# A change to a kernel

A Trainium2 kernel in Tile for eight cores. Each change is traced through the code before it is run; then its result is given, and at the end why.

## The inputs

From the reference program:

~~~python
kernel_name = 'mk_prb_d2_jaxref_r8_27717a'
~~~

The reference program's inputs, by name, type and shape, before any split over the cores:

~~~text
L0_attn_h: bfloat16 [32, 256, 128]
L0_attn_Wl: bfloat16 [128, 128]
L0_attn_Wr: bfloat16 [128, 128]
L0_attn_att_l: bfloat16 [1, 16]
L0_attn_att_r: bfloat16 [1, 16]
L0_attn_Wf: bfloat16 [128, 128]
L0_attn_ln_gamma: bfloat16 [128]
L0_attn_ln_beta: bfloat16 [128]
L0_ffn_w_gate: bfloat16 [352, 128]
L0_ffn_w_up: bfloat16 [352, 128]
L0_ffn_w_down: bfloat16 [128, 352]
L1_attn_Wqkv_w: bfloat16 [384, 128]
L1_attn_Wqkv_b: bfloat16 [384]
L1_attn_out_w: bfloat16 [128, 128]
L1_attn_out_b: bfloat16 [128]
L1_attn_distance_decay: bfloat16 [1]
L1_ffn_wg: bfloat16 [8, 128]
L1_ffn_bg: bfloat16 [8]
L1_ffn_Wgate: bfloat16 [8, 512, 128]
L1_ffn_Wup: bfloat16 [8, 512, 128]
L1_ffn_Wdown: bfloat16 [8, 128, 512]
~~~

## The kernel

This version passes the check below. Parts that the changes do not touch are left out, as marked.

~~~python
import contextlib
import ml_dtypes
import numpy as np
import concourse.bass as bass
from concourse import mybir
from concourse.dve_ops import TENSOR_TENSOR_REDUCE_MULT_MAX
F32 = mybir.dt.float32
BF16 = mybir.dt.bfloat16
I32 = mybir.dt.int32
ALU = mybir.AluOpType
ACT = mybir.ActivationFunctionType
AX = mybir.AxisListType
BIG = float(1.5 * 2.0**22)
SCALE = float(8.0**-0.5)
CAP = float(64.0 * 8.0**0.5)
def input_shard_spec():
    return {"L0_attn_h": (("core_a", "core_b", "hbm"), None, None)}
def kernel(tc, ins, outs):
    nc = tc.nc
    out = outs[0]
    V, S, G, T = nc.vector, nc.scalar, nc.gpsimd, nc.tensor
# ... lines 22 to 33 stand in the diff
    cf[:, 257] = pp_
    for g in range(4):
# ... lines 36 to 41 stand in the diff
    dr = np.zeros((2, 512), np.float32)
    dr[:, 256:384] = 128 - np.arange(128)
    dr[:, 384:512] = np.arange(128)
    cb_d = nc.inline_tensor(cb.astype(bf), name="c_cb")
    cf_d = nc.inline_tensor(cf, name="c_cf")
    hm_d = nc.inline_tensor(hm, name="c_hm")
    dr_d = nc.inline_tensor(dr, name="c_dr")
    with contextlib.ExitStack() as es:
# ... lines 50 to 64 stand in the diff
        for gi, nm in enumerate(["L0_ffn_w_gate", "L0_ffn_w_up"]):
            w = ins[nm]
            nc.scalar.dma_start(
                out=wall[:, gi * 384 : gi * 384 + 256].rearrange("p (c d) -> p c d", c=2),
                in_=w[0:256, :].rearrange("(c p) d -> p c d", p=128),
# ... lines 70 to 78 stand in the diff
        nc.sync.dma_start(out=wsm[:, 0, :], in_=ins["L0_attn_Wr"][:, :])
        nc.sync.dma_start(out=wsm[:, 1, :], in_=ins["L0_attn_Wf"][:, :])
        attr = cst.tile([128, 16], BF16, name="attr")
        nc.sync.dma_start(out=attr[:], in_=ins["L0_attn_att_r"][0, :].partition_broadcast(128))
        hmt = cst.tile([8, 128], F32, name="hmt")
        nc.sync.dma_start(out=hmt[:], in_=hm_d[:])
        gam = cst.tile([128, 128], BF16, name="gam")
        nc.sync.dma_start(out=gam[:], in_=ins["L0_attn_ln_gamma"][:].partition_broadcast(128))
        bet = cst.tile([128, 128], BF16, name="bet")
        nc.sync.dma_start(out=bet[:], in_=ins["L0_attn_ln_beta"][:].partition_broadcast(128))
        nc.sync.dma_start(out=wsm[:, 2:5, :], in_=ins["L1_attn_Wqkv_w"][:, :].rearrange("(c p) d -> p c d", p=128))
        nc.sync.dma_start(out=wsm[:, 5, :], in_=ins["L1_attn_out_w"][:, :])
        wgn = cst.tile([8, 128], BF16, name="wgn")
        nc.sync.dma_start(out=wgn[:], in_=ins["L1_ffn_wg"][:, :])
        ddb = cst.tile([128, 1], BF16, name="ddb")
        nc.sync.dma_start(out=ddb[:], in_=ins["L1_attn_distance_decay"][:].partition_broadcast(128))
        drt = cst.tile([2, 512], F32, name="drt")
        nc.sync.dma_start(out=drt[:], in_=dr_d[:])
        rows = cst.tile([2, 520], BF16, name="rows")
        nc.sync.dma_start(out=rows[:, 0:384], in_=ins["L1_attn_Wqkv_b"][:].partition_broadcast(2))
        nc.sync.dma_start(out=rows[:, 384:512], in_=ins["L1_attn_out_b"][:].partition_broadcast(2))
        nc.sync.dma_start(out=rows[:, 512:520], in_=ins["L1_ffn_bg"][:].partition_broadcast(2))
        moew = cst.tile([128, 2, 8, 4, 128], BF16, tag="ov", name="moew")
        moed = cst.tile([128, 8, 512], BF16, name="moed")
        for e in range(8):
# ... lines 104 to 109 stand in the diff
        G.memset(onesb[:], 1.0)
        mhalf = cst.tile([128, 8], F32, name="mhalf")
        G.memset(mhalf[:], -0.5)
        def layernorm(dst, src, js):
            n = len(js)
            st = wk.tile([128, 8, 6], F32, name="st")
            mv = wk.tile([128, 8, 2], F32, name="mv")
            for k, j in enumerate(js):
                V.bn_stats(out=st[:, k, :], in_=src[:, j, :])
                V.bn_aggr(out=mv[:, k, :], in_=st[:, k, :])
            rs = wk.tile([128, 8], F32, name="rs")
            G.tensor_scalar(out=rs[:, 0:n], in0=mv[:, 0:n, 1], scalar1=1e-5, scalar2=None, op0=ALU.add)
            G.tensor_tensor(out=rs[:, 0:n], in0=rs[:, 0:n], in1=mhalf[:, 0:n], op=ALU.pow)
            for k, j in enumerate(js):
                V.tensor_scalar(
                    out=dst[:, j, :], in0=src[:, j, :], scalar1=mv[:, k, 0:1], scalar2=rs[:, k : k + 1],
                    op0=ALU.subtract, op1=ALU.mult,
                )
        def quant_neg(dst, src, nb, shrink=0.0, pool_mul=False):
            am = wk.tile([128, 70], F32, tag="q_am", name="q_am")[:, 0:nb]
            inv = wk.tile([128, 70], F32, tag="q_inv", name="q_inv")[:, 0:nb]
            s3 = src.rearrange("p (b i) -> p b i", i=16)
            d3 = dst.rearrange("p (b i) -> p b i", i=16)
            V.tensor_reduce(out=am, in_=s3, axis=AX.X, op=ALU.max, apply_absolute_value=True)
            V.tensor_scalar(out=am, in0=am, scalar1=(1.0 + shrink) / 6.0, scalar2=1e-12, op0=ALU.mult, op1=ALU.max)
            V.reciprocal(out=inv, in_=am)
            r = wk.tile([128, 704], F32, tag="q_r", name="q_r")[:, 0 : nb * 16]
            r3 = r.rearrange("p (b i) -> p b i", i=16)
            (G if pool_mul else V).tensor_tensor(out=r3, in0=s3, in1=inv.unsqueeze(2).to_broadcast([128, nb, 16]), op=ALU.mult)
            m = wk.tile([128, 704], F32, tag="q_m", name="q_m")[:, 0 : nb * 16]
            S.activation(m, r, ACT.Abs, scale=float(2.0**22 - 4))
# ... lines 141 to 150 stand in the diff
                T.transpose(pt[:, k * 128 : (k + 1) * 128], src[:, hf * 4 + k, :], idf)
# ... lines 152 to 158 stand in the diff
            sl = slice(hf * 4, hf * 4 + 4)
            quant_neg(xq[:, sl, :].rearrange("p a b -> p (a b)"), xn[:, sl, :].rearrange("p a b -> p (a b)"), 32)
        wguT = cst.tile([128, 2, 384], F32, name="wguT")
        for gi in range(2):
            pt = tf()
            for c in range(3):
                T.transpose(pt[:, c * 128 : (c + 1) * 128], wq[:, (gi * 3 + c) * 128 : (gi * 3 + c + 1) * 128], idf)
            S.copy(out=wguT[:, gi, :], in_=pt[:, 0:384])
        wdT = cst.tile([128, 3, 128], F32, name="wdT")
        pt = tf()
        for c in range(3):
            n = 128 if c < 2 else 96
            T.transpose(pt[:n, c * 128 : (c + 1) * 128], wq[:, 768 + c * 128 : 768 + c * 128 + n], idf)
            S.copy(out=wdT[:n, c, :], in_=pt[:n, c * 128 : (c + 1) * 128])
        tr4(xqT, xq, 0)
        tr4(xqT, xq, 1)
        wT = cst.tile([128, 6, 128], BF16, name="wT")
        pt = tb()
        for i in range(6):
            T.transpose(pt[:, i * 128 : (i + 1) * 128], wsm[:, i, :], idb)
        S.copy(out=wT[:].rearrange("p a b -> p (a b)"), in_=pt[:, 0:768])
        wrf = cst.tile([128, 2, 128], F32, name="wrf")
        S.copy(out=wrf[:], in_=wT[:, 0:2, :])
        wgT = cst.tile([128, 8], BF16, name="wgT")
        pt = tb()
        T.transpose(pt[:, 0:8], wgn[:], cbt[0:8, 0:8])
# ... lines 185 to 191 stand in the diff
                pf = po_.tile([128, 512], F32, tag="o", name="psc")
                for k in range(4):
                    T.matmul(pf[:, k * 128 : (k + 1) * 128], lhsT=xnT[:, hf * 4 + k, :], rhs=wrf[:, 0, :], start=True, stop=True)
                S.copy(out=fr[:, hf * 4 : hf * 4 + 4, :].rearrange("p a b -> p (a b)"), in_=pf[:])
            lk = cst.tile([128, 8, 128], F32, name="lk", tag="xq")
            V.scalar_tensor_tensor(out=lk[:], in0=fr[:], scalar=0.01, in1=fr[:], op0=ALU.mult, op1=ALU.max)
            lk4 = lk[:].rearrange("p j (h d) -> p (j h) d", d=16)
            G.tensor_tensor(out=lk4, in0=lk4, in1=attr[:].unsqueeze(1).to_broadcast([128, 64, 16]), op=ALU.mult)
            sr = cst.tile([128, 8, 8], F32, name="sr")
            V.tensor_reduce(out=sr[:].rearrange("p a b -> p (a b)"), in_=lk4, axis=AX.X, op=ALU.add)
            srk = cst.tile([128, 2, 4, 8], F32, name="srk")
            V.tensor_copy(out=srk[:], in_=sr[:].rearrange("p (b k) h -> p k b h", k=2))
            psr = po_.tile([128, 512], F32, tag="o", name="psc")
            for k in range(2):
                T.transpose(psr[0:32, k * 128 : (k + 1) * 128], srk[:, k, :, :].rearrange("p b h -> p (b h)"), idf)
            nmx = cst.tile([32, 1], F32, name="nmx")
            V.tensor_reduce(out=nmx[:], in_=psr[0:32, 0:256], axis=AX.X, op=ALU.max, negate=True)
            pT = cst.tile([32, 256], F32, name="pT")
            sm = cst.tile([32, 1], F32, name="sm")
            S.activation(pT[:], psr[0:32, 0:256], ACT.Exp, bias=nmx[:], accum_out=sm[:])
            V.reciprocal(out=sm[:], in_=sm[:])
            V.tensor_scalar(out=pT[:], in0=pT[:], scalar1=sm[:], scalar2=None, op0=ALU.mult)
            pp = po_.tile([128, 512], F32, tag="o", name="psc")
            for k in range(2):
                T.transpose(pp[:, k * 32 : (k + 1) * 32], pT[:, k * 128 : (k + 1) * 128], cft[0:32, 0:32])
            p0 = cst.tile([128, 64], F32, name="p0")
            V.tensor_copy(out=p0[:], in_=pp[:, 0:64])
            pr = po_.tile([128, 512], F32, tag="o", name="psc")
            for b in range(4):
                for k in range(2):
                    T.matmul(
                        pr[0:8, b * 128 : (b + 1) * 128], lhsT=p0[:, k * 32 + b * 8 : k * 32 + b * 8 + 8],
# ... lines 224 to 226 left out
            V.tensor_tensor(
                out=rm[:], in0=pr[0:8, :].rearrange("p (b e) -> p b e", b=4), in1=hmt[:].unsqueeze(1).to_broadcast([8, 4, 128]),
                op=ALU.mult,
            )
            pc = po_.tile([128, 512], F32, tag="o", name="psc")
            for b in range(4):
                T.matmul(pc[:, b * 128 : (b + 1) * 128], lhsT=rm[:, b, :], rhs=ones[0:8, :], start=True, stop=True)
            ctxB = cst.tile([128, 512], F32, name="ctxB")
            S.copy(out=ctxB[:], in_=pc[:])
            pfh = po_.tile([128, 512], F32, tag="o", name="psc")
            for b in range(4):
                T.matmul(pfh[:, b * 128 : (b + 1) * 128], lhsT=ctxB[:, b * 128 : (b + 1) * 128], rhs=wrf[:, 1, :], start=True, stop=True)
            V.tensor_tensor(
                out=y[:].rearrange("p (b k) d -> p b k d", k=2), in0=xn[:].rearrange("p (b k) d -> p b k d", k=2),
                in1=pfh[:].rearrange("p (b d) -> p b d", b=4).unsqueeze(2).to_broadcast([128, 4, 2, 128]), op=ALU.add,
            )
            layernorm(y, y, range(8))
            G.tensor_tensor(out=y[:], in0=y[:], in1=gam[:].unsqueeze(1).to_broadcast([128, 8, 128]), op=ALU.mult)
            G.tensor_tensor(out=y[:], in0=y[:], in1=bet[:].unsqueeze(1).to_broadcast([128, 8, 128]), op=ALU.add)
            G.tensor_tensor(out=y[:], in0=y[:], in1=xb[:], op=ALU.add)
        nad = cst.tile([128, 1], F32, name="nad")
        V.tensor_scalar(out=nad[:], in0=ddb[:], scalar1=-1.0, scalar2=None, op0=ALU.mult)
        V.tensor_tensor(out=nad[:], in0=nad[:], in1=ddb[:], op=ALU.min)
        dec = cst.tile([128, 130], F32, name="dec")
        S.activation(dec[:], cft[:, 128:258], ACT.Exp, scale=nad[:])
        drw = cst.tile([2, 512], F32, name="drw", tag="drw")
        S.activation(drw[:], drt[:], ACT.Exp, scale=nad[0:2, :])
        dh = cst.tile([2, 512], BF16, name="dh")
        V.tensor_copy(out=dh[:], in_=drw[:])
        V.tensor_tensor(out=drw[:], in0=drw[:], in1=dh[:], op=ALU.subtract)
        V.tensor_scalar(out=drw[:], in0=drw[:], scalar1=cft[0:2, 263:264], scalar2=None, op0=ALU.mult)
        brow = cst.tile([2, 512], BF16, name="brow")
        V.scalar_tensor_tensor(out=brow[:], in0=dh[:], scalar=cft[0:2, 262:263], in1=drw[:], op0=ALU.mult, op1=ALU.add)
        x1 = [cst.tile([128, 2, 128], F32, name=f"x1_{b}") for b in range(4)]
        hhs, hqs, hqTs = {}, {}, {}
        def ffn_up(b):
            pg, pu = two(), two()
            hh = hhs[b] = wk.tile([128, 2, 352], F32, name="hh")
            for k in range(2):
                T.matmul(pg[k][:, 0:352], lhsT=xqT[:, 2 * b + k, :], rhs=wguT[:, 0, 0:352], start=True, stop=True)
                S.activation(hh[:, k, :], pg[k][:, 0:352], ACT.Silu)
            for k in range(2):
                T.matmul(pu[k][:, 0:352], lhsT=xqT[:, 2 * b + k, :], rhs=wguT[:, 1, 0:352], start=True, stop=True)
                V.tensor_tensor(out=hh[:, k, :], in0=hh[:, k, :], in1=pu[k][:, 0:352], op=ALU.mult)
        def ffn_q(b):
            hqs[b] = wk.tile([128, 704], F32, name="hq")
            quant_neg(hqs[b][:], hhs[b][:].rearrange("p k n -> p (k n)"), 44)
        def ffn_down(b):
            hq = hqs[b]
            ph = two()
            hqT = wk.tile([128, 2, 384], F32, name="hqT")
            for k in range(2):
                for c in range(3):
                    n = 128 if c < 2 else 96
                    T.transpose(ph[k][:n, c * 128 : (c + 1) * 128], hq[:, k * 352 + c * 128 : k * 352 + c * 128 + n], idf)
                S.copy(out=hqT[:, k, 0:256], in_=ph[k][:, 0:256])
                S.copy(out=hqT[0:96, k, 256:384], in_=ph[k][0:96, 256:384])
            hqTs[b] = hqT
        def ffn_out(b):
            hqT = hqTs[b]
            po = tf()
            for k in range(2):
                for c in range(3):
                    n = 128 if c < 2 else 96
                    T.matmul(
                        po[:, k * 128 : (k + 1) * 128], lhsT=hqT[:n, k, c * 128 : (c + 1) * 128], rhs=wdT[:n, c, :],
                        start=(c == 0), stop=(c == 2),
                    )
# ... lines 295 to 301 stand in the diff
        for b in range(4):
# ... lines 303 to 315 stand in the diff
            V.tensor_tensor(out=hl[:, 3, :, :], in0=zw[:], in1=hl[:, 1, :, :], op=ALU.subtract)
        def flip(b):
            hl = hls[b]
            pt = tb()
            for s in range(4):
                for k in range(2):
# ... lines 322 to 328 stand in the diff
            pq = two()
            x_ = X[b] = wk.tile([128, 4, 512], BF16, name="X")
            for qk in range(2):
                o = pq[qk]
                T.matmul(o, lhsT=wT[:, 2 + qk, :], rhs=xT[:, 0:2, :].rearrange("p a b -> p (a b)"), start=True, stop=False)
                T.matmul(o, lhsT=wT[:, 2 + qk, :], rhs=xT[:, 2:4, :].rearrange("p a b -> p (a b)"), start=False, stop=False)
                T.matmul(o, lhsT=rows[:, qk * 128 : (qk + 1) * 128], rhs=brow[:], start=False, stop=True)
                S.copy(out=x_[:, 2 * qk, :], in_=o)
                V.tensor_tensor(out=x_[:, 2 * qk + 1, :], in0=o, in1=x_[:, 2 * qk, :], op=ALU.subtract)
            for g in range(4):
                for c, (q0, k0) in enumerate(((0, 2), (1, 2), (0, 3), (1, 3))):
                    nc.sync.dma_start(
                        out=stk[b][c:128:4, g, :, :, :].rearrange("p a w s -> p a (w s)"),
                        in_=x_[32 * g : 32 * g + 32, q0 : k0 + 1 : k0 - q0, :],
                    )
            pv = tf()
            for k in range(2):
                o = pv[:, k * 128 : (k + 1) * 128]
                T.matmul(o, lhsT=xT[:, 0, k * 128 : (k + 1) * 128], rhs=wT[:, 4, :], start=True, stop=False)
                T.matmul(o, lhsT=onesb[:, 0:128], rhs=rows[0:1, 256:384], start=False, stop=True)
                o = pv[:, 256 + k * 8 : 264 + k * 8]
                T.matmul(o, lhsT=xT[:, 0, k * 128 : (k + 1) * 128], rhs=wgT[:], start=True, stop=False)
                T.matmul(o, lhsT=xT[:, 2, k * 128 : (k + 1) * 128], rhs=wgT[:], start=False, stop=False)
# ... lines 352 to 357 stand in the diff
            for n, (ch, off) in enumerate(((0, 0), (0, 1), (1, 0), (1, 1))):
                oc = ch ^ off
                for i2 in range(2):
                    rs_ = slice(64 * q + 32 * i2, 64 * q + 32 * i2 + 32)
                    T.matmul(
                        p_[i2][:, ch * 256 + oc * 128 : ch * 256 + oc * 128 + 128],
                        lhsT=st_[rs_, g, 1 - qside, off, ch * 128 : ch * 128 + 128],
                        rhs=st_[rs_, g, qside, off, oc * 128 : oc * 128 + 128],
                        start=(n == 0), stop=True, skip_group_check=True,
                    )
            return p_
        def m_true(b):
            mcol = wk.tile([128, 2, 4, 32], F32, name="mcol")
            V.memset(mcol[:], 0.0)
            moff = wk.tile([128, 2, 4, 4], F32, name="moff")
            for g in range(4):
                for q in range(2):
                    p_ = products(b, g, q, 1)
                    for i2 in range(2):
                        i = 2 * q + i2
                        for ch in range(2):
                            junk = wk.tile([128, 128], F32, name="junk")
                            V.custom_op(
                                TENSOR_TENSOR_REDUCE_MULT_MAX, out=junk[:], in0=p_[i2][:, ch * 384 : ch * 384 + 128], in1=dec[:, 0:128],
                                s0=-3.0e38, s1=1.0, accum_out=mcol[:, ch, i, g : g + 1],
                            )
                        v5 = p_[i2].rearrange("p (x s) -> p x s", x=4)[:, 1:3, :]
                        V.tensor_reduce(out=moff[:, :, i, g], in_=v5, axis=AX.X, op=ALU.max)
            V.tensor_tensor(out=mcol[:, :, :, 0:4], in0=mcol[:, :, :, 0:4], in1=moff[:], op=ALU.max)
# ... lines 387 to 393 stand in the diff
            qk = wk.tile([128, 256], BF16, name="qkd")
# ... lines 395 to 408 stand in the diff
                        for ch in range(2):
                            T.matmul(
# ... lines 411 to 428 stand in the diff
                    P = w3.tile([128, 2, 256], BF16, name="P", tag="P")
# ... lines 430 to 450 stand in the diff
            ob = wk.tile([128, 2, 16, 8], BF16, name="ob")
            V.tensor_tensor(out=ob[:], in0=att[b][:, :, :, 0:8], in1=den[:].unsqueeze(3).to_broadcast([128, 2, 16, 8]), op=ALU.mult)
            pt = tb()
            for k in range(2):
                T.transpose(pt[:, k * 128 : (k + 1) * 128], ob[:, k, :, :].rearrange("p a b -> p (a b)"), idb)
            obT = wk.tile([128, 256], BF16, name="obT")
            S.copy(out=obT[:], in_=pt[:, 0:256])
            pp = tf()
            for k in range(2):
                o = pp[:, k * 128 : (k + 1) * 128]
# ... lines 461 to 468 stand in the diff
                    pt = po_.tile([128, 1024], BF16, tag="o", name="psw")
                    for k in range(8):
                        T.transpose(pt[:, k * 128 : (k + 1) * 128], moew[:, gi, e2 * 2 + k // 4, k % 4, :], idb)
                    S.copy(out=wguM[:, gi, e2 * 2 : e2 * 2 + 2, :].rearrange("p a b -> p (a b)"), in_=pt[:])
                pt = po_.tile([128, 1024], BF16, tag="o", name="psw")
# ... lines 474 to 482 stand in the diff
            if t == 4:
                expert_weights()
                stk23 = cst.tile([128, 2, 4, 2, 2, 256], BF16, tag="ov", name="stk23")
                stk += [stk23[:, k, :, :, :, :] for k in range(2)]
# ... lines 487 to 536 stand in the diff
            cc.remote_dma_broadcast_einops(every[:], mine[:].rearrange("p a b -> p (a b)"), remote_sem=recv, repeat="R p f -> S p R f")
            cc.wait_inc(recv, 16, acquire=[every[:]])
        for r in range(8):
            eng = nc.sync if r % 2 else nc.scalar
            eng.dma_start(
                out=out[r * 4 : (r + 1) * 4, :, :].rearrange("b (j p) d -> p (b j) d", p=128),
                in_=every[:, r, :].rearrange("p (a d) -> p a d", d=128),
            )
~~~

## The check

Each version is built for the chip and then run in the instruction-level simulator with its race detector on. The run must end, and the outputs must be finite and agree with the reference within bounds. A version can fail by a data race, a semaphore race, a deadlock, NaN or inf, wrong values, a read of memory that it has not written, or a refusal by the build. The simulator fills memory that was never written with NaN and refuses most reads of bytes that still belong to an earlier tile. Tile gives a tile its slot at its first write; tiles of one tag take their slots in the order in which the code first writes them, while other ready work may be reordered; a deadlock over slots is found when the kernel is built.

## Change 1, to the kernel above

~~~diff
--- before.py
+++ after.py
@@ -22,12 +22,14 @@
     bf = ml_dtypes.bfloat16
     eye = np.eye(128)
     pp_ = np.arange(128)
-    cb = np.zeros((128, 128 * 2 + 512), np.float32)
+    cb = np.zeros((128, 128 * 4 + 512), np.float32)
     cb[:, 0:128] = eye
     cb[pp_, 128 + 32 * ((pp_ % 32) // 8) + pp_ // 32] = 1
     for g in range(4):
         cb[pp_ % 32 == g, 256 + g * 128 : 256 + (g + 1) * 128] = -1
-    cf = np.zeros((128, 128 + 128 + 8), np.float32)
+    cb[:, 768:896] = pp_[:, None] < pp_[None, :]
+    cb[:, 896:1024] = 1
+    cf = np.zeros((128, 128 + 128 + 8 + 8 + 8 + 64 + 24 + 24), np.float32)
     cf[:, 0:128] = eye
     cf[:, 128:256] = np.abs(pp_[:, None] - pp_[None, :])
     cf[:, 256] = 128 - pp_
@@ -36,6 +38,11 @@
         cf[(pp_ % 32) // 8 == g, 258 + g] = 1
     cf[0, 262] = 1
     cf[1, 263] = 1
+    cf[:, 264:272] = np.arange(8)
+    cf[:, 272:280] = 1024 * np.arange(8)
+    cf[:, 280:344] = (np.arange(8)[None, :] < np.arange(8)[:, None]).astype(np.float32).reshape(-1)
+    cf[:, 344:368] = np.arange(24)
+    cf[:, 368:392] = 128 * np.arange(24)
     hm = np.zeros((8, 128), np.float32)
     for h in range(8):
         hm[h, h * 16 : h * 16 + 16] = 1
@@ -50,15 +57,15 @@
         cst = es.enter_context(tc.sbuf_pool(name="cst", bufs=1))
         wk = es.enter_context(tc.sbuf_pool(name="wk", bufs=2))
         w3 = es.enter_context(tc.sbuf_pool(name="w3", bufs=8))
-        pt_ = es.enter_context(tc.psum_pool(name="pt", bufs=7))
-        po_ = es.enter_context(tc.psum_pool(name="po", bufs=1))
+        pt_ = es.enter_context(tc.psum_pool(name="pt", bufs=6))
+        po_ = es.enter_context(tc.psum_pool(name="po", bufs=2))
         def tb():
             return pt_.tile([128, 1024], BF16, tag="t", name="pst")
         def tf():
             return pt_.tile([128, 512], F32, tag="t", name="pst")
         def two():
             return [tf()[:], tf()[:]]
-        xb = cst.tile([128, 8, 128], BF16, name="xb")
+        xb = cst.tile([128, 8, 128], BF16, name="xb", tag="xb")
         nc.sync.dma_start(out=xb[:], in_=ins["L0_attn_h"][:, :, :].rearrange("b (j p) d -> p (b j) d", p=128))
         wall = cst.tile([128, 1120], BF16, name="wall")
         V.memset(wall[:, 0:768], 0.0)
@@ -70,9 +77,9 @@
             )
             nc.scalar.dma_start(out=wall[:96, gi * 384 + 256 : gi * 384 + 384], in_=w[256:352, :])
         nc.scalar.dma_start(out=wall[:, 768:1120], in_=ins["L0_ffn_w_down"][:, :])
-        cft = cst.tile([128, 264], F32, name="cft")
+        cft = cst.tile([128, 392], F32, name="cft")
         nc.sync.dma_start(out=cft[:], in_=cf_d[:])
-        cbt = cst.tile([128, 768], BF16, name="cbt")
+        cbt = cst.tile([128, 1024], BF16, name="cbt")
         nc.sync.dma_start(out=cbt[:], in_=cb_d[:])
         idf, idb = cft[:, 0:128], cbt[:, 0:128]
         wsm = cst.tile([128, 6, 128], BF16, name="wsm")
@@ -104,6 +111,14 @@
             for gi, nm in enumerate(["L1_ffn_Wgate", "L1_ffn_Wup"]):
                 nc.sync.dma_start(out=moew[:, gi, e, :, :], in_=ins[nm][e, :, :].rearrange("(c p) d -> p c d", p=128))
             nc.sync.dma_start(out=moed[:, e, :], in_=ins["L1_ffn_Wdown"][e, :, :])
+        Xs = nc.dram_tensor("moe_in", [8192, 128], BF16)
+        Ys = nc.dram_tensor("moe_out", [3072, 128], BF16)
+        zero = cst.tile([128, 2048], BF16, name="zero", tag="wq")
+        G.memset(zero[:], 0.0)
+        for k in range(4):
+            nc.sync.dma_start(
+                out=Xs[k * 2048 : (k + 1) * 2048, :].rearrange("(p a) d -> p (a d)", p=128), in_=zero[:]
+            )
         ones = cst.tile([128, 128], F32, name="ones")
         G.memset(ones[:], 1.0)
         onesb = cst.tile([1, 512], BF16, name="onesb")
@@ -141,10 +156,10 @@
             V.scalar_tensor_tensor(out=r, in0=m, scalar=BIG, in1=r, op0=ALU.max, op1=ALU.add)
             V.scalar_tensor_tensor(out=r, in0=m, scalar=BIG, in1=r, op0=ALU.max, op1=ALU.subtract)
             G.tensor_tensor(out=d3, in0=r3, in1=am.unsqueeze(2).to_broadcast([128, nb, 16]), op=ALU.mult)
-        xn = cst.tile([128, 8, 128], F32, name="xn")
+        xn = cst.tile([128, 8, 128], F32, name="xn", tag="xn")
         xq = cst.tile([128, 8, 128], F32, name="xq", tag="xq")
-        xqT = cst.tile([128, 8, 128], F32, name="xqT")
-        xnT = cst.tile([128, 8, 128], F32, name="xnT")
+        xqT = cst.tile([128, 8, 128], F32, name="xqT", tag="xqT")
+        xnT = cst.tile([128, 8, 128], F32, name="xnT", tag="xnT")
         def tr4(dst, src, hf):
             pt = tf()
             for k in range(4):
@@ -152,7 +167,7 @@
             S.copy(out=dst[:, hf * 4 : hf * 4 + 4, :].rearrange("p a b -> p (a b)"), in_=pt[:])
         layernorm(xn, xb, range(0, 4))
         layernorm(xn, xb, range(4, 8))
-        wq = cst.tile([128, 1120], F32, name="wq", tag="y")
+        wq = cst.tile([128, 1120], F32, name="wq", tag="wq")
         for c0, n in ((0, 384), (384, 384), (768, 352)):
             quant_neg(wq[:, c0 : c0 + n], wall[:, c0 : c0 + n], n // 16, 2.0**-22)
         for hf in range(2):
@@ -185,7 +200,7 @@
         S.copy(out=wgT[:], in_=pt[:, 0:8])
         tr4(xnT, xn, 0)
         tr4(xnT, xn, 1)
-        y = cst.tile([128, 8, 128], F32, name="y", tag="y")
+        y = cst.tile([128, 8, 128], F32, name="y", tag="wq")
         def attn0():
             fr = cst.tile([128, 8, 128], F32, name="fr")
             for hf in range(2):
@@ -295,7 +310,6 @@
             V.tensor_tensor(
                 out=x1[b][:], in0=y[:, 2 * b : 2 * b + 2, :], in1=po[:, 0:256].rearrange("p (k d) -> p k d", k=2), op=ALU.add
             )
-        xhT = cst.tile([128, 1024], BF16, name="xhT")
         lg = cst.tile([128, 8, 8], F32, name="lg")
         stk = [cst.tile([128, 4, 2, 2, 256], BF16, name=f"stk{k}") for k in range(2)]
         X, vv = {}, []
@@ -303,13 +317,14 @@
             vv.append(cst.tile([128, 2, 16, 9], BF16, name=f"vv{b}"))
             G.memset(vv[b][:, :, :, 8:9], 1.0)
         hls, xTs = {}, {}
+        xhl = [cst.tile([128, 4, 2, 128], BF16, name=f"xhl{b}") for b in range(4)]
         def ln2(b):
             z = wk.tile([128, 2, 128], F32, name="z")
             layernorm(z, x1[b], range(2))
             zw = wk.tile([128, 2, 128], F32, name="zw")
             for k in range(2):
                 V.tensor_scalar(out=zw[:, k, :], in0=z[:, k, :], scalar1=dec[:, 128 + k : 129 + k], scalar2=None, op0=ALU.mult)
-            hl = hls[b] = wk.tile([128, 4, 2, 128], BF16, name="hl")
+            hl = hls[b] = xhl[b]
             V.tensor_copy(out=hl[:, 0, :, :], in_=z[:])
             V.tensor_copy(out=hl[:, 1, :, :], in_=zw[:])
             V.tensor_tensor(out=hl[:, 2, :, :], in0=z[:], in1=hl[:, 0, :, :], op=ALU.subtract)
@@ -322,7 +337,6 @@
                     T.transpose(pt[:, (s * 2 + k) * 128 : (s * 2 + k + 1) * 128], hl[:, s, k, :], idb)
             xT = wk.tile([128, 4, 256], BF16, name="xT")
             S.copy(out=xT[:].rearrange("p a b -> p (a b)"), in_=pt[:])
-            G.tensor_copy(out=xhT[:, b * 256 : (b + 1) * 256], in_=xT[:, 0, :])
             xTs[b] = xT
         def proj(b):
             xT = xTs[b]
@@ -352,6 +366,159 @@
                 T.matmul(o, lhsT=onesb[:, 0:128], rhs=rows[0:1, 512:520], start=False, stop=True)
             S.copy(out=vv[b][:, :, :, 0:8], in_=pv[:, 0:256].rearrange("p (k h d) -> p k h d", k=2, d=8))
             S.copy(out=lg[:, 2 * b : 2 * b + 2, :], in_=pv[:, 256:272].rearrange("p (k e) -> p k e", k=2))
+        wguM = cst.tile([128, 2, 8, 512], BF16, name="wguM")
+        wdM = cst.tile([128, 8, 4, 128], BF16, name="wdM")
+        mx8 = cst.tile([128, 8, 8], F32, name="mx8")
+        ix8 = cst.tile([128, 8, 8], mybir.dt.uint32, name="ix8")
+        oh = cst.tile([128, 2, 8, 8], F32, name="oh")
+        Mc = cst.tile([128, 9, 8], BF16, name="Mc")
+        G.memset(Mc[:, 0, :], 0.0)
+        slot = cst.tile([128, 2, 8], F32, name="slot")
+        sidx = cst.tile([128, 2, 8], I32, name="sidx")
+        iota8 = cft[:, 264:272]
+        def route(b):
+            js = slice(2 * b, 2 * b + 2)
+            for j in (2 * b, 2 * b + 1):
+                V.max(out=mx8[:, j, :], in_=lg[:, j, :])
+                V.max_index(out=ix8[:, j, :], in_max=mx8[:, j, :], in_values=lg[:, j, :])
+            ixf = wk.tile([128, 2, 2], F32, name="ixf")
+            V.tensor_copy(out=ixf[:], in_=ix8[:, js, 0:2].rearrange("p j k -> p k j"))
+            V.tensor_tensor(
+                out=oh[:, :, js, :], in0=iota8.unsqueeze(1).unsqueeze(1).to_broadcast([128, 2, 2, 8]),
+                in1=ixf[:].unsqueeze(3).to_broadcast([128, 2, 2, 8]), op=ALU.is_equal,
+            )
+            M = wk.tile([128, 2, 8], BF16, name="M")
+            V.tensor_tensor(out=M[:], in0=oh[:, 0, js, :], in1=oh[:, 1, js, :], op=ALU.add)
+            for k in range(2):
+                V.tensor_tensor(out=Mc[:, 2 * b + k + 1, :], in0=Mc[:, 2 * b + k, :], in1=M[:, k, :], op=ALU.add)
+            pr = tf()
+            T.matmul(pr[:, 0:16], lhsT=cbt[:, 768:896], rhs=M[:].rearrange("p a b -> p (a b)"), start=True, stop=False)
+            T.matmul(pr[:, 0:16], lhsT=cbt[:, 896:1024], rhs=Mc[:, js, :].rearrange("p a b -> p (a b)"), start=False, stop=True)
+            pe = wk.tile([128, 2, 8], F32, name="pe")
+            V.tensor_tensor(
+                out=pe[:], in0=pr[:, 0:16].rearrange("p (a b) -> p a b", a=2),
+                in1=cft[:, 272:280].unsqueeze(1).to_broadcast([128, 2, 8]), op=ALU.add,
+            )
+            pk = wk.tile([128, 2, 2, 8], F32, name="pk")
+            V.tensor_tensor(out=pk[:], in0=oh[:, :, js, :], in1=pe[:].unsqueeze(1).to_broadcast([128, 2, 2, 8]), op=ALU.mult)
+            V.tensor_reduce(out=slot[:, :, js], in_=pk[:], axis=AX.X, op=ALU.add)
+            V.tensor_copy(out=sidx[:, :, js], in_=slot[:, :, js])
+            for k in range(2):
+                for j in range(2):
+                    d = G.indirect_dma_start(
+                        out=Xs[:, :], out_offset=bass.IndirectOffsetOnAxis(ap=sidx[:, k, 2 * b + j : 2 * b + j + 1], axis=0),
+                        in_=xhl[b][:, 0, j, :], in_offset=None,
+                    )
+                    tc.declare_no_dep(d.ins, group="scatter", reason="every (token, expert) pair has a row of its own")
+                    tc.add_to_no_dep_group("scatter", d.ins)
+        gidx = cst.tile([128, 2, 8], I32, name="gidx")
+        wt = cst.tile([128, 2, 8], F32, name="wt")
+        blke = cst.tile([128, 24], I32, name="blke")
+        blkr = cst.tile([128, 24], I32, name="blkr")
+        shs = [None]
+        def layout():
+            pr = tf()
+            T.matmul(pr[:, 0:8], lhsT=cbt[:, 896:1024], rhs=Mc[:, 8, :], start=True, stop=True)
+            nb = cst.tile([128, 8], F32, name="nb")
+            V.tensor_scalar(out=nb[:], in0=pr[:, 0:8], scalar1=1.0 / 128, scalar2=63.5 / 128, op0=ALU.mult, op1=ALU.add)
+            V.tensor_scalar(out=nb[:], in0=nb[:], scalar1=float(2.0**23), scalar2=float(-(2.0**23)), op0=ALU.add, op1=ALU.add)
+            t8 = cst.tile([128, 8, 8], F32, name="t8")
+            V.tensor_tensor(
+                out=t8[:], in0=cft[:, 280:344].rearrange("p (a b) -> p a b", a=8), in1=nb[:].unsqueeze(1).to_broadcast([128, 8, 8]),
+                op=ALU.mult,
+            )
+            b0 = cst.tile([128, 8], F32, name="b0")
+            V.tensor_reduce(out=b0[:], in_=t8[:], axis=AX.X, op=ALU.add)
+            V.tensor_tensor(out=nb[:], in0=nb[:], in1=b0[:], op=ALU.add)
+            sh = shs[0] = cst.tile([128, 8], F32, name="sh")
+            V.scalar_tensor_tensor(out=sh[:], in0=b0[:], scalar=128.0, in1=cft[:, 272:280], op0=ALU.mult, op1=ALU.subtract)
+            t24 = cst.tile([128, 24, 8], F32, name="t24")
+            io24 = cft[:, 344:368]
+            V.tensor_tensor(
+                out=t24[:], in0=nb[:].unsqueeze(1).to_broadcast([128, 24, 8]), in1=io24.unsqueeze(2).to_broadcast([128, 24, 8]),
+                op=ALU.is_le,
+            )
+            be = cst.tile([128, 24], F32, name="be")
+            V.tensor_reduce(out=be[:], in_=t24[:], axis=AX.X, op=ALU.add)
+            V.tensor_scalar(out=be[:], in0=be[:], scalar1=7.0, scalar2=None, op0=ALU.min)
+            V.tensor_copy(out=blke[:], in_=be[:])
+            V.tensor_tensor(
+                out=t24[:], in0=be[:].unsqueeze(2).to_broadcast([128, 24, 8]), in1=iota8.unsqueeze(1).to_broadcast([128, 24, 8]),
+                op=ALU.is_equal,
+            )
+            V.tensor_tensor(out=t24[:], in0=t24[:], in1=sh[:].unsqueeze(1).to_broadcast([128, 24, 8]), op=ALU.mult)
+            V.tensor_reduce(out=be[:], in_=t24[:], axis=AX.X, op=ALU.add)
+            V.tensor_tensor(out=be[:], in0=cft[:, 368:392], in1=be[:], op=ALU.subtract)
+            V.tensor_scalar(out=be[:], in0=be[:], scalar1=0.0, scalar2=8064.0, op0=ALU.max, op1=ALU.min)
+            V.tensor_copy(out=blkr[:], in_=be[:])
+        def weights():
+            s16 = cst.tile([128, 16, 8], F32, name="s16")
+            V.tensor_tensor(
+                out=s16[:], in0=oh[:].rearrange("p k j e -> p (k j) e"), in1=shs[0][:].unsqueeze(1).to_broadcast([128, 16, 8]), op=ALU.mult
+            )
+            g16 = cst.tile([128, 16], F32, name="g16")
+            V.tensor_reduce(out=g16[:], in_=s16[:], axis=AX.X, op=ALU.add)
+            V.tensor_tensor(out=g16[:], in0=g16[:], in1=slot[:].rearrange("p k j -> p (k j)"), op=ALU.add)
+            V.tensor_copy(out=gidx[:].rearrange("p k j -> p (k j)"), in_=g16[:])
+            df = cst.tile([128, 8], F32, name="df")
+            V.tensor_tensor(out=df[:], in0=mx8[:, :, 1], in1=mx8[:, :, 0], op=ALU.subtract)
+            S.activation(df[:], df[:], ACT.Exp)
+            dn = cst.tile([128, 8], F32, name="dn")
+            V.tensor_scalar(out=dn[:], in0=df[:], scalar1=1.0, scalar2=None, op0=ALU.add)
+            V.reciprocal(out=wt[:, 0, :], in_=dn[:])
+            V.tensor_tensor(out=wt[:, 1, :], in0=df[:], in1=wt[:, 0, :], op=ALU.mult)
+        nreason = "block experts are clamped to 0..7 and block rows to 0..8064"
+        def experts(gi):
+            _, er = nc.values_load_multi_w_load_instructions(
+                blke[0:1, gi * 4 : gi * 4 + 4], engines=[mybir.EngineType.PE], min_val=0, max_val=7,
+                skip_runtime_bounds_check_because=nreason,
+            )
+            _, rr = nc.values_load_multi_w_load_instructions(
+                blkr[0:1, gi * 4 : gi * 4 + 4], engines=[mybir.EngineType.SP], min_val=0, max_val=8064,
+                skip_runtime_bounds_check_because=nreason,
+            )
+            xs = wk.tile([128, 4, 128], BF16, name="xs")
+            for k in range(4):
+                nc.sync.dma_start(out=xs[:, k, :], in_=Xs[bass.ds(rr[k], 128), :])
+            pt = tb()
+            for k in range(4):
+                T.transpose(pt[:, k * 128 : (k + 1) * 128], xs[:, k, :], idb)
+            xsT = wk.tile([128, 512], BF16, name="xsT")
+            V.tensor_copy(out=xsT[:], in_=pt[:, 0:512])
+            hT = cst.tile([128, 4, 512], BF16, name="hT", tag="xqT" if gi % 2 else "xnT")
+            for c in range(4):
+                pg, pu = two()
+                for k in range(4):
+                    for w_, o in ((0, pg), (1, pu)):
+                        T.matmul(
+                            o[:, k * 128 : (k + 1) * 128],
+                            lhsT=wguM[:, w_, bass.ds(er[k], 1), c * 128 : (c + 1) * 128].rearrange("p a b -> p (a b)"),
+                            rhs=xsT[:, k * 128 : (k + 1) * 128], start=True, stop=True,
+                        )
+                sg = w3.tile([128, 512], BF16, name="sg", tag="P")
+                S.activation(sg[:], pg, ACT.Silu)
+                V.tensor_tensor(out=hT[:, c, :], in0=sg[:], in1=pu, op=ALU.mult)
+            po = tf()
+            for k in range(4):
+                for c in range(4):
+                    T.matmul(
+                        po[:, k * 128 : (k + 1) * 128], lhsT=hT[:, c, k * 128 : (k + 1) * 128],
+                        rhs=wdM[:, bass.ds(er[k], 1), c, :].rearrange("p a b -> p (a b)"), start=(c == 0), stop=(c == 3),
+                    )
+            ys = wk.tile([128, 4, 128], BF16, name="ys")
+            S.copy(out=ys[:].rearrange("p a b -> p (a b)"), in_=po[:])
+            nc.sync.dma_start(out=Ys[gi * 512 : (gi + 1) * 512, :].rearrange("(a p) d -> p a d", p=128), in_=ys[:])
+        gys = []
+        def collect(j):
+            for k in range(2):
+                G.indirect_dma_start(
+                    out=gys[0][:, k, j, :], out_offset=None, in_=Ys[:, :],
+                    in_offset=bass.IndirectOffsetOnAxis(ap=gidx[:, k, j : j + 1], axis=0),
+                )
+        def combine(j):
+            o = x1[j // 2][:, j % 2, :]
+            for k in range(2):
+                V.scalar_tensor_tensor(out=o, in0=gys[0][:, k, j, :], scalar=wt[:, k, j : j + 1], in1=o, op0=ALU.mult, op1=ALU.add)
         dblk = dec[:, 0:128].unsqueeze(1).to_broadcast([128, 2, 128])
         def products(b, g, q, qside):
             st_, p_ = stk[b], two()
@@ -387,7 +554,7 @@
             pt = tf()
             for ch in range(2):
                 T.transpose(pt[:, ch * 128 : (ch + 1) * 128], mcol[:, ch, :, :].rearrange("p a b -> p (a b)"), idf)
-            mT = wk.tile([128, 256], BF16, name="mT")
+            mT = mTs[b] = cst.tile([128, 256], BF16, name=f"mT{b}")
             V.tensor_copy(out=mT[:], in_=pt[:, 0:256])
             return mT
         def m_hat(b):
@@ -395,14 +562,15 @@
             V.tensor_tensor(out=qk[:], in0=X[b][:, 0, 0:256], in1=X[b][:, 2, 0:256], op=ALU.mult)
             pt = tf()
             T.matmul(pt[:, 0:256], lhsT=cbt[:, 128:256], rhs=qk[:], start=True, stop=True)
-            mT = wk.tile([128, 256], BF16, name="mT")
+            mT = mTs[b] = cst.tile([128, 256], BF16, name=f"mT{b}")
             V.tensor_scalar(out=mT[:], in0=pt[:, 0:256], scalar1=0.0, scalar2=CAP, op0=ALU.max, op1=ALU.add)
             return mT
         att = [cst.tile([128, 2, 16, 9], F32, name=f"att{b}") for b in range(4)]
-        def attend(b, exact):
-            mT = m_true(b) if exact else m_hat(b)
-            po = po_.tile([128, 512], F32, tag="o", name="pso")
-            def values(g, q, Ps):
+        mTs = {}
+        def attend(bs):
+            pos = {}
+            def values(b, g, q, Ps):
+                po = pos[b]
                 for i2 in range(2):
                     h = 4 * g + 2 * q + i2
                     for sc in range(2):
@@ -411,18 +579,20 @@
                                 po[:, sc * 144 + h * 9 : sc * 144 + h * 9 + 9], lhsT=Ps[i2][:, ch, sc * 128 : (sc + 1) * 128],
                                 rhs=vv[b][:, ch, h, :], start=(ch == 0), stop=(ch == 1),
                             )
-            def scale(g, q, p_):
+                if (g, q) == (3, 1):
+                    V.tensor_copy(out=att[b][:].rearrange("p a h d -> p (a h d)"), in_=po[:, 0:288])
+            def scale(p_):
                 for i2 in range(2):
                     v4 = p_[i2].rearrange("p (x s) -> p x s", x=4)[:, 0:4:3, :]
                     V.tensor_tensor(out=v4, in0=v4, in1=dblk, op=ALU.mult)
-            def expo(g, q, p_):
+            def expo(b, g, q, p_):
                 Ps = []
                 for i2 in range(2):
                     i = 2 * q + i2
                     T.matmul(
                         p_[i2].rearrange("p (c s) -> p c s", c=2),
                         lhsT=cbt[32 * i : 32 * i + 32, 256 + g * 128 : 256 + (g + 1) * 128],
-                        rhs=mT[32 * i : 32 * i + 32, :].unsqueeze(1).to_broadcast([32, 2, 256]), start=False, stop=True,
+                        rhs=mTs[b][32 * i : 32 * i + 32, :].unsqueeze(1).to_broadcast([32, 2, 256]), start=False, stop=True,
                         skip_group_check=True,
                     )
                 for i2 in range(2):
@@ -430,21 +600,21 @@
                     S.activation(P[:].rearrange("p a b -> p (a b)"), p_[i2], ACT.Exp, scale=SCALE)
                     Ps.append(P)
                 return Ps
-            gq = [(g, q) for g in range(4) for q in range(2)]
+            items = [(b, g, q) for b in bs for g in range(4) for q in range(2)]
             pend, outs_ = [], []
-            for n in range(len(gq) + 2):
-                if n < len(gq):
-                    p_ = products(b, *gq[n], 0)
-                    scale(*gq[n], p_)
-                    pend.append((gq[n], p_))
-                if 1 <= n <= len(gq):
-                    (g, q), p_ = pend.pop(0)
-                    outs_.append((g, q, expo(g, q, p_)))
+            for n in range(len(items) + 2):
+                if n < len(items):
+                    b = items[n][0]
+                    if b not in pos:
+                        pos[b] = po_.tile([128, 512], F32, tag="o", name="pso")
+                    p_ = products(*items[n], 0)
+                    scale(p_)
+                    pend.append((items[n], p_))
+                if 1 <= n <= len(items):
+                    it, p_ = pend.pop(0)
+                    outs_.append((*it, expo(*it, p_)))
                 if n >= 2:
                     values(*outs_.pop(0))
-                if n < len(gq):
-                    yield
-            V.tensor_copy(out=att[b][:].rearrange("p a h d -> p (a h d)"), in_=po[:, 0:288])
         def outproj(b):
             den = wk.tile([128, 2, 16], F32, name="den")
             V.reciprocal(out=den[:], in_=att[b][:, :, :, 8])
@@ -461,8 +631,6 @@
                 T.matmul(o, lhsT=obT[:, k * 128 : (k + 1) * 128], rhs=wT[:, 5, :], start=True, stop=False)
                 T.matmul(o, lhsT=onesb[:, 0:128], rhs=rows[0:1, 384:512], start=False, stop=True)
             V.tensor_tensor(out=x1[b][:], in0=x1[b][:], in1=pp[:, 0:256].rearrange("p (k d) -> p k d", k=2), op=ALU.add)
-        wguM = cst.tile([128, 2, 8, 512], BF16, name="wguM")
-        wdM = cst.tile([128, 8, 4, 128], BF16, name="wdM")
         def expert_weights():
             for e2 in range(4):
                 for gi in range(2):
@@ -474,9 +642,8 @@
                 for k in range(8):
                     T.transpose(pt[:, k * 128 : (k + 1) * 128], moed[:, e2 * 2 + k // 4, (k % 4) * 128 : (k % 4 + 1) * 128], idb)
                 S.copy(out=wdM[:, e2 * 2 : e2 * 2 + 2, :, :].rearrange("p a b c -> p (a b c)"), in_=pt[:])
-        EXACT = False
-        stages = (ffn_up, ffn_q, ffn_down, ffn_out, ln2, flip, proj)
-        stk23 = None
+        att = [cst.tile([128, 2, 16, 9], F32, name=f"att{b}") for b in range(4)]
+        stages = (ffn_up, ffn_q, ffn_down, ffn_out, ln2, flip, proj, m_hat, route)
         for t in range(len(stages) + 3):
             if t == 1:
                 attn0()
@@ -487,50 +654,25 @@
             for k in range(len(stages)):
                 if 0 <= t - k < 4:
                     stages[k](t - k)
-        with tc.manual_schedule(engines={mybir.EngineType.PE}):
-            for b in range(4):
-                for _ in attend(b, EXACT):
-                    pass
-        mx8 = cst.tile([128, 8, 8], F32, name="mx8")
+        layout()
+        weights()
+        PEO = {mybir.EngineType.PE}
+        with tc.manual_schedule(engines=PEO):
+            attend([0])
+        for gi in range(6):
+            experts(gi)
+        gy = cst.tile([128, 2, 8, 128], BF16, name="gy", tag="xn")
+        gys.append(gy)
         for j in range(8):
-            V.max(out=mx8[:, j, :], in_=lg[:, j, :])
-        wt = cst.tile([128, 8, 8], F32, name="wt")
-        V.tensor_tensor(out=wt[:], in0=lg[:], in1=mx8[:, :, 0:1].to_broadcast([128, 8, 8]), op=ALU.subtract)
-        S.activation(wt[:], wt[:], ACT.Exp)
-        V.tensor_tensor(out=lg[:], in0=lg[:], in1=mx8[:, :, 1:2].to_broadcast([128, 8, 8]), op=ALU.is_ge)
-        V.tensor_tensor(out=wt[:], in0=wt[:], in1=lg[:], op=ALU.mult)
-        wsum = cst.tile([128, 8], F32, name="wsum")
-        V.tensor_reduce(out=wsum[:], in_=wt[:], axis=AX.X, op=ALU.add)
-        V.reciprocal(out=wsum[:], in_=wsum[:])
-        V.tensor_tensor(out=wt[:], in0=wt[:], in1=wsum[:].unsqueeze(2).to_broadcast([128, 8, 8]), op=ALU.mult)
+            collect(j)
+        with tc.manual_schedule(engines=PEO):
+            attend([1, 2, 3])
+        mine = cst.tile([128, 8, 128], BF16, name="mine", tag="xb")
         for b in range(4):
             outproj(b)
-        mine = cst.tile([128, 8, 128], BF16, name="mine")
-        for hf in range(2):
-            for e in range(8):
-                xs = xhT[:, hf * 512 : (hf + 1) * 512]
-                hT = wk.tile([128, 4, 512], BF16, name="hT", tag="hT")
-                for c in range(4):
-                    pg, pu = two()
-                    T.matmul(pg, lhsT=wguM[:, 0, e, c * 128 : (c + 1) * 128], rhs=xs, start=True, stop=True)
-                    T.matmul(pu, lhsT=wguM[:, 1, e, c * 128 : (c + 1) * 128], rhs=xs, start=True, stop=True)
-                    sg = w3.tile([128, 512], BF16, name="sg", tag="P")
-                    S.activation(sg[:], pg, ACT.Silu)
-                    V.tensor_tensor(out=hT[:, c, :], in0=sg[:], in1=pu, op=ALU.mult)
-                po = tf()
-                for k in range(4):
-                    for c in range(4):
-                        T.matmul(
-                            po[:, k * 128 : (k + 1) * 128], lhsT=hT[:, c, k * 128 : (k + 1) * 128], rhs=wdM[:, e, c, :],
-                            start=(c == 0), stop=(c == 3),
-                        )
-                for k in range(4):
-                    j = hf * 4 + k
-                    o = x1[j // 2][:, j % 2, :]
-                    V.scalar_tensor_tensor(
-                        out=mine[:, j, :] if e == 7 else o, in0=po[:, k * 128 : (k + 1) * 128], scalar=wt[:, j, e : e + 1], in1=o,
-                        op0=ALU.mult, op1=ALU.add,
-                    )
+            combine(2 * b)
+            combine(2 * b + 1)
+            V.tensor_copy(out=mine[:, 2 * b : 2 * b + 2, :], in_=x1[b][:])
         every = cst.tile([128, 8, 1024], BF16, tag="ov", name="every")
         with tc.collective(replica_groups=[list(range(8))], shared_outs=[every[:]], sems=1) as cc:
             (recv,) = cc.sems
~~~

### Trace

1. The hunks, in order.
- Constants: `cb` grows to 1024 columns and `cf` to 392.
- PSUM pools: `pt` goes from 7 to 6 buffers, `po` from 1 to 2. `xb` gets a tag.
- `cft` and `cbt` grow to match.
- New DRAM `Xs` [8192,128] and `Ys` [3072,128]. `zero` takes tag "wq" and fills `Xs` with four DMAs.
- Tags: `xn`, `xqT` and `xnT` get tags; `wq` and `y` move to tag "wq".
- `xhT` goes. `hl` becomes four `xhl{b}` tiles in `cst`.
- New `route`, `layout`, `weights`, `experts`, `collect`, `combine`, with their tiles. `wguM` and `wdM` move up.
- `mT` becomes four `cst` tiles. `attend` takes a list of batches. `att` is created twice.
- The tail runs sparse expert blocks. `gy` uses tag "xn", `mine` uses "xb", `hT` uses "xqT"/"xnT".

2. Routing arithmetic. `cbt[:, 768:896]` holds p < m, so the first matmul gives an exclusive count of earlier partitions. The ones matmul over `Mc[:, js, :]` adds earlier columns. For b=0 it reads Mc columns 0 and 1: column 0 by `G.memset(Mc[:, 0, :], 0.0)`, column 1 by the k=0 trip. For b=3 it reads 6 and 7, and the loop writes up to 8. Counts per partition stay at or below 8, exact in bf16. An expert holds at most 1024 tokens, so rank + 1024·e lies in 0..8191. Rows do not collide.

3. Block layout. `nb` is round(count/128 + 63.5/128): count 0 gives 0, 1 gives round(0.504)=1, 128 gives round(1.496)=1, 129 gives 2. At most 23 blocks are used for 2048 pairs, within 24. `be` counts ends at or below the block number, clamped to 7. The row is 128·blk − (128·b0 − 1024·e), clamped to 8064 = 8192 − 128. The gather index is slot + sh[e], the same mapping. Weights are 1/(1+e^d) and e^d/(1+e^d), equal to the removed softmax over two. The arithmetic closes.

4. `Xs` bytes: is a row read without a write? Each of four DMAs writes 2048 rows, 16 per partition, 4096 bytes, so all 8192 rows are filled before the scatters overwrite some. `declare_no_dep` names only group "scatter", whose members write distinct rows. The fills are not in that group. All 3072 rows of `Ys` are stored by six `experts` calls of 512. No unwritten read is found.

5. Slot reuse. Tag "wq" (bufs=1) is first written by `zero`, then `wq`, then `y`. `zero` is released by its four DMAs, which need nothing from `wq`. `gy` follows `xn`, whose last readers are in `attn0`. `hT` for gi=0 follows `xnT`, gi=1 follows `xqT`, and gi=2 waits for the gi=0 down matmuls already issued. `mine` follows `xb`. No cycle appears.

6. PSUM banks: do 6 `pt` slots suffice? In `attend`, at trip n the products take two tiles while item n−1 holds two until its exponentials, so four live, at most six with overlap. `ffn_up` holds four. `experts` holds two, plus `po`. For `po_`, `pos[1]`, `pos[2]`, `pos[3]` share 2 slots: `pos[3]` is first written after values (1,3,1), followed by the copy that frees slot one. 6 + 2 = 8 banks. Closed.

7. `X` has 2 buffers and `m_hat` now reads it one stage after `proj`. At t=8, proj(2) needs a slot; X[0]'s reader m_hat(0) was issued at t=7. Closed. `att` is rebound before any call; the first four tiles are never written, and the second four have the same names.

8. SBUF space. `xhl`, `mT{b}`, `xs`, `xsT`, `ys` and the routing tiles are added, while `hT`, `xhT`, `mine` and `hl` give space back. Per partition, padded to 32 bytes, `cst` first.
- xb 2048, wall 2240, cft 1568, cbt 2048, wsm 1536, attr 32, hmt 512, gam 256, bet 256, wgn 256, ddb 32, drt 2048, rows 1056: 13,888.
- ov 16384, moed 8192, wq 4480, ones 512, onesb 1024, mhalf 32: running 44,512.
- xn, xq, xqT, xnT 16384; wguT 3072, wdT 1536, wT 1536, wrf 1024, wgT 32: 68,096.
- attn0: fr 4096, sr 256, srk 256, nmx 32, pT 1024, sm 32, p0 256, rm 2048 (its lines are left out; [8,4,128] fp32 from its uses), ctxB 2048: 78,144.
- nad 32, dec 544, drw 2048, dh 1024, brow 1024, x1 4096, lg 256: 87,168.
- stk0 and stk1 16384, vv 2304, xhl 8192, wguM 16384, wdM 8192: 138,624.
- mx8 256, ix8 256, oh 512, Mc 160, slot, sidx, gidx, wt 64 each, blke and blkr 96 each: 140,256.
- layout 1216, weights 640, mT 2048, att 4608 counted once: 148,768.

9. Pool `wk`, one buffer: st 192, mv 64, rs 32, q_am 288, q_inv 288, q_r 2816, q_m 2816, hh 2816, hq 2816, hqT 3072, z 1024, zw 1024, xT 2048, X 4096, ixf 32, M 32, pe 64, pk 128, qkd 512, xs 1024, xsT 1024, ys 1024, den 128, ob 512, obT 512. The sum is 28,384; two buffers make 56,768. `m_true` is never called, so its tiles do not count. `w3` is 8 × 1024 = 8192. The total is 148,768 + 56,768 + 8,192 = 213,728 bytes.

10. The limit. The Trainium skill's page "SBUF — State Buffer" gives 224 KiB active less 16 KiB of descriptor scratch on trn2, about 208 KiB: 212,992 bytes. The total is 736 bytes over. Does padding explain it? Unpadded, the tiles shrink by only some 250 bytes, so the sum stays over. Does the former version fit under the same count? The net growth is 3,456 bytes: constants +1024; xhl against hl and xhT +2048; mT +1024; hT −8192; mine −2048; xs/xsT/ys +6144; routing tiles, `layout`, `weights` and small `wk` tiles +3680; old wt and wsum −224. That leaves 210,272 before, which fits. The count agrees with the passing code and exceeds the limit only now.

11. Remaining operands. Indirect DMAs are on `G`, as the DMA page requires. No `G` instruction touches PSUM: `pr`, `pt` and `po` are read by V and S. Register offsets in the `wguM` and `wdM` slices keep dim 0 as partitions. `values_load_multi_w_load_instructions` has an unseen body; its bounds match the clamps.

12. Weighing. Routing, slots and banks close. The one fault left is space: 213,728 bytes asked of about 212,992, met at build before any run and the same on every schedule. The margin is small and the limit is stated as approximate, so some doubt stays. Forecast: the build refuses the kernel for lack of SBUF.

Verdict before the run: the build refuses it (chance of passing: 32 in 100).

### Result

The version passed the check.

## Why change 1 passed

A near version was refused by the build:

~~~text
ValueError: Not enough space for pool "wk" with 63.4375 kb per partition, max_allocated=0 in MemoryType.SB. There was 58.5625 kb per partition left
Pool allocated at kernel.py:68
~~~

From that version to this one (the hunks that bear on the fault; one other is left out):

~~~diff
--- before.py
+++ after.py
@@ -66,5 +66,5 @@
         def two():
             return [tf()[:], tf()[:]]
-        xb = cst.tile([128, 8, 128], BF16, name="xb")
+        xb = cst.tile([128, 8, 128], BF16, name="xb", tag="xb")
         nc.sync.dma_start(out=xb[:], in_=ins["L0_attn_h"][:, :, :].rearrange("b (j p) d -> p (b j) d", p=128))
         wall = cst.tile([128, 1120], BF16, name="wall")
@@ -157,8 +157,8 @@
             V.scalar_tensor_tensor(out=r, in0=m, scalar=BIG, in1=r, op0=ALU.max, op1=ALU.subtract)
             G.tensor_tensor(out=d3, in0=r3, in1=am.unsqueeze(2).to_broadcast([128, nb, 16]), op=ALU.mult)
-        xn = cst.tile([128, 8, 128], F32, name="xn")
+        xn = cst.tile([128, 8, 128], F32, name="xn", tag="xn")
         xq = cst.tile([128, 8, 128], F32, name="xq", tag="xq")
-        xqT = cst.tile([128, 8, 128], F32, name="xqT")
-        xnT = cst.tile([128, 8, 128], F32, name="xnT")
+        xqT = cst.tile([128, 8, 128], F32, name="xqT", tag="xqT")
+        xnT = cst.tile([128, 8, 128], F32, name="xnT", tag="xnT")
         def tr4(dst, src, hf):
             pt = tf()
@@ -486,5 +486,5 @@
             xsT = wk.tile([128, 512], BF16, name="xsT")
             V.tensor_copy(out=xsT[:], in_=pt[:, 0:512])
-            hT = wk.tile([128, 4, 512], BF16, name="hT", tag="hT")
+            hT = cst.tile([128, 4, 512], BF16, name="hT", tag="xqT" if gi % 2 else "xnT")
             for c in range(4):
                 pg, pu = two()
@@ -509,9 +509,9 @@
             S.copy(out=ys[:].rearrange("p a b -> p (a b)"), in_=po[:])
             nc.sync.dma_start(out=Ys[gi * 512 : (gi + 1) * 512, :].rearrange("(a p) d -> p a d", p=128), in_=ys[:])
-        gy = cst.tile([128, 2, 8, 128], BF16, name="gy")
+        gys = []
         def collect(j):
             for k in range(2):
                 G.indirect_dma_start(
-                    out=gy[:, k, j, :], out_offset=None, in_=Ys[:, :],
+                    out=gys[0][:, k, j, :], out_offset=None, in_=Ys[:, :],
                     in_offset=bass.IndirectOffsetOnAxis(ap=gidx[:, k, j : j + 1], axis=0),
                 )
@@ -662,9 +662,11 @@
         for gi in range(6):
             experts(gi)
+        gy = cst.tile([128, 2, 8, 128], BF16, name="gy", tag="xn")
+        gys.append(gy)
         for j in range(8):
             collect(j)
         with tc.manual_schedule(engines=PEO):
             attend([1, 2, 3])
-        mine = cst.tile([128, 8, 128], BF16, name="mine")
+        mine = cst.tile([128, 8, 128], BF16, name="mine", tag="xb")
         for b in range(4):
             outproj(b)
~~~

The change could most easily have broken on SBUF space. The message decides it: pool "wk" asked 63.4375 kb with 58.5625 kb left, 4.875 kb short.

In the near version `hT` stood in `wk`: 4096 bytes twice, 8 KiB. Now `hT = cst.tile([128, 4, 512], BF16, name="hT", tag="xqT" if gi % 2 else "xnT")` lies in slots of equal size, so `wk` falls to 55.4375 kb. `gy` (4096 bytes) takes `tag="xn"` and `mine` (2048 bytes) takes `tag="xb"`, each the size of its former owner, so `cst` loses 6 KiB and 64.5625 kb is left. Even if the 8 KiB of `w3` still had to come out of that, 63.4375 kb is needed.

Sharing is safe because the old tiles are finished. `gy` is first written by the `collect` calls, which stand after the `experts` calls, so its first write follows `xn`; the readers of `xn` end in `attn0`. `xnT` ends there too, and `xqT` ends in `ffn_up`. `xb` is last read in `in1=xb[:]`.

On a chip. No chip run of this version is shown, and a pass in the simulator leaves that open.

The trace in hindsight. Step 10 went wrong: "The total is 736 bytes over." The skill page gives "≈208 KiB usable", and the step used it as a limit exact to the byte, against a sum that takes `rm` from its uses as a separate slot. By the message at least 1152 bytes are spare, so sum and limit together were off by at least 1888 bytes; which of the two was wrong is not shown. The same step's "exceeds the limit only now" and step 12's "The one fault left is space" rest on that figure and are false with it.

The printed sizes do not prove an excess. They show a net growth of 3,456 bytes and reuse of equal slots by `hT`, `gy` and `mine`, which points to a layout trimmed to fit; a 736-byte excess over a limit given as approximate should have stayed a doubt.

Step 9's 56,768 bytes for `wk` is exactly the 55.4375 kb that the message implies. Step 5 closed the slot reuse correctly, though it did not name the ends of `xqT` and `xb`. No second fault was named.

To carry over. When a change moves large tiles onto tags of tiles that are already dead, check equal size and the old tile's last reader. Do not forecast a refusal from a hand sum that exceeds an approximate limit by less than the sum's own uncertainty.
